# A change to a kernel

A Trainium2 kernel in Tile for eight cores. Each change is traced through the code before it is run; then its result is given, and at the end why.

## The inputs

From the reference program:

~~~python
kernel_name = 'mk_flamingo_gated_d1_seqx_r4_e34afb'
~~~

The reference program's inputs, by name, type and shape, before any split over the cores:

~~~text
x: bfloat16 [2, 1024, 256]
ctx_1024: bfloat16 [2, 77, 256]
g_xattn: bfloat16 [1]
g_ffn: bfloat16 [1]
L0_xattn_Wq: bfloat16 [256, 256]
L0_xattn_bq: bfloat16 [256]
L0_xattn_Wk: bfloat16 [256, 256]
L0_xattn_bk: bfloat16 [256]
L0_xattn_Wv: bfloat16 [256, 256]
L0_xattn_bv: bfloat16 [256]
L0_xattn_Wo: bfloat16 [256, 256]
L0_xattn_bo: bfloat16 [256]
L0_ffn_router_w: bfloat16 [8, 256]
L0_ffn_w1: bfloat16 [8, 256, 1024]
L0_ffn_b1: bfloat16 [8, 1024]
L0_ffn_w2: bfloat16 [8, 1024, 256]
L0_ffn_b2: bfloat16 [8, 256]
~~~

## The kernel

This version passes the check below. Parts that the changes do not touch are left out, as marked.

~~~python
import numpy as np
import ml_dtypes
import concourse.tile as tile
from concourse import bass, mybir
from concourse.libnrt import (
    PhysicalAddress,
    get_dma_mask_from_physical,
    logical_to_physical_core_id,
)
F32 = mybir.dt.float32
BF16 = mybir.dt.bfloat16
ALU = mybir.AluOpType
ACT = mybir.ActivationFunctionType
AX = mybir.AxisListType
NK = 77
NKP = 80
NITER = 4
CAP = 384
SL = 64
GROUPS = [list(range(8))]
PIECES = ((0, 4), (4, 8), (8, 10))
def input_shard_spec():
    return {
        "x": ("core_a", ("core_b", "hbm"), None),
        "ctx_1024": ("core_a", None, None),
    }
def _consts():
    p = np.arange(128)
    c = np.arange(128)
    ca = np.concatenate(
        [np.eye(128), (p[:, None] // 16 == np.arange(8)[None, :])], axis=1
    ).astype(ml_dtypes.bfloat16)
    cb = np.concatenate(
        [
            -np.eye(128),
            (p[:, None] % 16 == np.arange(16)[None, :]),
            (p[:, None] <= c[None, :]),
            np.tile(-64.0 * np.arange(8)[None, :], (128, 1)),
        ],
        axis=1,
    ).astype(ml_dtypes.bfloat16)
    iota = np.tile(np.arange(1, 513)[None, :], (128, 1)).astype(np.float16)
    cf = np.concatenate(
        [
            np.tile(np.arange(8)[None, :], (128, 1)),
            np.tile(64.0 * np.arange(8)[None, :], (128, 1)),
            np.tile(64.0 * np.arange(8)[None, :] + SL + 0.5, (128, 2)),
            np.full((128, 2), -0.5),
        ],
        axis=1,
    ).astype(np.float32)
    return ca, cb, iota, cf
def kernel(tc: tile.TileContext, ins: dict, outs: list) -> None:
    nc = tc.nc
    V, S, G, T, SP = nc.vector, nc.scalar, nc.gpsimd, nc.tensor, nc.sync
# ... lines 56 to 69 left out
    ):
        def bank(i, shape, dt=F32):
            return pp.tile(shape, dt, tag=f"b{i}", name=f"ps{i}")
        ca = sb.tile([128, 136], BF16, name="ca")
        cb = sb.tile([128, 280], BF16, name="cb")
        iota = sb.tile([128, 512], mybir.dt.float16, name="iota")
        cf = sb.tile([128, 34], F32, name="cf")
        ident, maskk = ca[:, 0:128], ca[:, 128:136]
        nident, ind16, tri, m64 = cb[:, 0:128], cb[:, 128:144], cb[:, 144:272], cb[:, 272:280]
        iota8, c64, lim8 = cf[:, 0:8], cf[:, 8:16], cf[:, 16:32]
        xt = sb.tile([128, 2, 256], BF16, name="xt")
        ct = sb.tile([128, 256], BF16, name="ct")
        wq = sb.tile([128, 2, 256], BF16, name="wq")
        wk = sb.tile([128, 2, 256], BF16, name="wk")
        wv = sb.tile([128, 2, 256], BF16, name="wv")
        wo = sb.tile([128, 2, 256], BF16, name="wo")
        rq = sb.tile([1, 256], BF16, name="rq")
        rk = sb.tile([1, 256], BF16, name="rk")
        rv = sb.tile([1, 256], BF16, name="rv")
        ro = sb.tile([1, 264], BF16, name="ro")
        gt = sb.tile([128, 2], BF16, name="gt")
        sm_rows = sb.tile([98, 128], BF16, name="sm_rows")
        w1 = sb.tile([128, 8, 2, 1024], BF16, name="w1")
        w2 = sb.tile([128, 8, 8, 256], BF16, name="w2")
        msk = sb.tile([1, 8], F32, name="msk")
        ones = sb.tile([128, 256], BF16, name="ones")
        neg = sb.tile([128, 128], BF16, name="neg")
        nmean = sb.tile([128, 128], BF16, name="nmean")
        mhalf = sb.tile([128, 2], F32, name="mhalf")
        kblk = sb.tile([128, 2, NKP, 16], BF16, name="kblk")
        vblk = sb.tile([128, 2, NKP, 16], BF16, name="vblk")
        ex = sb.tile([128, 2, 256], BF16, name="ex")
        onesf = sb.tile([1, 128], F32, name="onesf")
        allr = sb.tile([128, 8, 2, 256], BF16, name="allr")
        def half(name):
            return ins[name].rearrange("(k p) d -> p k d", p=128)
# ... lines 106 to 143 left out
        def stats(nm):
            st = sb.tile([128, 2, 6], F32, name=nm + "st")
            mv = sb.tile([128, 2, 2], F32, name=nm + "mv")
            ve = sb.tile([128, 2], F32, name=nm + "ve")
            rs = sb.tile([128, 2], F32, name=nm + "rs")
            return st, mv, ve, rs
        st, mv, ve, rs = stats("ln1")
        st2, mv2, ve2, rs2 = stats("ln2")
        kT1 = sb.tile([128, NK], BF16, name="kT1")
        ctT = sb.tile([128, 2, NK], BF16, name="ctT")
        ksum = sb.tile([128, 2], F32, name="ksum")
        kbar = sb.tile([128, 2, 8], BF16, name="kbar")
        xn = sb.tile([128, 2, 256], BF16, name="xn")
        xnT = sb.tile([128, 2, 256], BF16, name="xnT")
        qT = sb.tile([128, 2, 256], BF16, name="qT")
        tg = sb.tile([128, 2], F32, name="tg")
        smx = sb.tile([128, 2, 16, 7], F32, name="smx")
        mb = sb.tile([128, 2, 16], F32, name="mb")
        s7 = sb.tile([128, 2, 16], F32, name="s7")
        mx = sb.tile([128, 2, 16], F32, name="mx")
        t0 = sb.tile([128, 2, 16], F32, name="t0")
        rc = sb.tile([128, 2, 16], F32, name="rc")
        dl = sb.tile([128, 2, 8, 16], BF16, name="dl")
        R = [[sb.tile([128, b - a, 128], BF16, name=f"r{t}{a}") for a, b in PIECES] for t in range(2)]
        M = [[sb.tile([128, b - a, 128], BF16, name=f"m{t}{a}") for a, b in PIECES] for t in range(2)]
        vT = sb.tile([128, 2, NK], BF16, name="vT")
        tT = sb.tile([128, 98], BF16, name="tT")
# ... lines 171 to 173 left out
        rwc = sb.tile([128, 2, 8], BF16, name="rwc")
        woT = sb.tile([128, 2, 256], BF16, name="woT")
        wor = sb.tile([128, 2, 8], BF16, name="wor")
        sd = sb.tile([128, 2], F32, name="sd")
        lgx = sb.tile([128, 2, 8], F32, name="lgx")
        vw = sb.tile([128, 10, 264], BF16, name="vw")
        x1 = sb.tile([128, 2, 256], F32, name="x1")
        h2 = sb.tile([128, 2, 256], BF16, name="h2")
        oh = sb.tile([128, 2, 8], BF16, name="oh")
        ls = sb.tile([128, 2, 8], F32, name="ls")
        m8 = sb.tile([128, 2, 8], F32, name="m8")
        ix = sb.tile([128, 2, 8], mybir.dt.uint32, name="ix")
        ixf = sb.tile([128, 2], F32, name="ixf")
# ... lines 187 to 194 left out
        ):
            V.memset(ones[:], 1.0)
            V.memset(neg[:], -1.0 / 128)
            for blk in (kblk, vblk):
                V.memset(blk[:, 0, :, 8:16], 0.0)
                V.memset(blk[:, 1, :, 0:8], 0.0)
                V.memset(blk[:, 0, NK:, 0:8], 0.0)
                V.memset(blk[:, 1, NK:, 8:16], 0.0)
            V.memset(nmean[:], -1.0 / 256)
            warm = bank(7, [128, 256])
            def dummy(n):
                for _ in range(n):
                    T.matmul(warm[:], ones[:, :128], ones[:], start=True, stop=True)
            dummy(11)
            for t in range(2):
                V.bn_stats(st[:, t, :], xt[:, t, :])
            for t in range(2):
                V.bn_aggr(mv[:, t, :], st[:, t, :])
            V.tensor_scalar(ve[:], mv[:, :, 1], 1e-5, None, ALU.add)
            G.tensor_tensor(rs[:], ve[:], mhalf[:], ALU.pow)
# ... lines 215 to 253 left out
            V.tensor_tensor(
                kblk[:, 0, :NK, 0:8],
                kps[:, 0, :].unsqueeze(2).to_broadcast([128, NK, 8]),
                maskk.unsqueeze(1).to_broadcast([128, NK, 8]),
                ALU.mult,
            )
            G.tensor_tensor(
                kblk[:, 1, :NK, 8:16],
                kT1[:].unsqueeze(2).to_broadcast([128, NK, 8]),
                maskk.unsqueeze(1).to_broadcast([128, NK, 8]),
                ALU.mult,
            )
            xtp = bank(2, [128, 2, 2, 128], BF16)
            qps = bank(3, [128, 2, 2, 128])
            dummy(3)
            for t in range(2):
                for k in range(2):
                    T.transpose(
                        xtp[:, t, k, :], xn[:, t, k * 128 : (k + 1) * 128], ident
                    )
                S.copy(xnT[:, :, t * 128 : (t + 1) * 128], xtp[:, t])
            for m in range(2):
                T.matmul(
                    qps[:, :, m, :],
                    rq[:, m * 128 : (m + 1) * 128],
                    ones[0:1, :256],
                    start=(m == 0),
                    stop=False,
                    skip_group_check=True,
                )
            def q_proj(t):
                for m in range(2):
                    for k in range(2):
                        T.matmul(
                            qps[:, t, m, :],
                            wq[:, k, m * 128 : (m + 1) * 128],
                            xnT[:, k, t * 128 : (t + 1) * 128],
                            start=False,
                            stop=(k == 1),
                            skip_group_check=True,
                        )
                S.activation(
                    qT[:, :, t * 128 : (t + 1) * 128], qps[:, t], ACT.Copy, scale=0.25
                )
            V.tensor_reduce(ksum[:], kps[:], AX.X, ALU.add)
            for m in range(2):
                V.tensor_scalar(
                    kbar[:, m, :], maskk, ksum[:, m : m + 1], 1.0 / NK, ALU.mult, ALU.mult
                )
            SPB = ((4, 5, 3, 4), (5, 3, 4, 5))
            PB = ((0, 1, 2), (3, 4, 5))
            P = [[None] * 3, [None] * 3]
            spt = {}
            def score(t, j):
                sp_ = bank(SPB[t][j], [128, NK, 4])
                T.matmul(
                    sp_[:],
                    qT[:, j // 2, t * 128 : (t + 1) * 128],
                    kblk[:, j // 2, :NK, j * 4 : j * 4 + 4],
                    start=True,
                    stop=True,
                )
                spt[t, j] = sp_
            def red(t, j):
                V.tensor_reduce(
                    smx[:, t, j * 4 : j * 4 + 4, :],
                    spt[t, j][:].rearrange("p (j g) h -> p h g j", g=7),
                    AX.X,
                    ALU.max,
                )
            def p_scores(t, pi):
                a, b = PIECES[pi]
                pb = bank(PB[t][pi], [128, b - a, 128])
                for i in range(a, b):
                    for m in range(2):
                        T.matmul(
                            pb[:, i - a, :],
                            kblk[:, m, i * 8 : i * 8 + 8, :].rearrange("p k h -> p (k h)"),
                            qT[:, m, t * 128 : (t + 1) * 128],
                            start=(i == a and m == 0),
                            stop=False,
                            skip_group_check=True,
                        )
                P[t][pi] = pb
            mpt = []
            kwb = []
            def keep_warm(n):
                if not kwb:
                    kwb.append(bank(7, [128, 256]))
                for _ in range(n):
                    T.matmul(kwb[0][:], ones[:, :128], ones[:], start=True, stop=True)
            def mean_scores():
                mps = bank(6, [128, 2, 16])
                for t in range(2):
                    for m in range(2):
                        T.matmul(
                            mps[:, t, m * 8 : (m + 1) * 8],
                            qT[:, m, t * 128 : (t + 1) * 128],
                            kbar[:, m, :],
                            start=(t == 0 and m == 0),
                            stop=True,
                            skip_group_check=True,
                        )
                mpt.append(mps)
            def mean_bound():
                V.tensor_scalar(mb[:], mpt[0][:], 1.0 / 7 - 1.0 / NK, None, ALU.add)
            def tail1(t):
                V.tensor_reduce(mx[:, t], smx[:, t], AX.X, ALU.max)
                V.tensor_reduce(s7[:, t], smx[:, t], AX.X, ALU.add)
            def tail2(t):
                V.scalar_tensor_tensor(
                    t0[:, t], mx[:, t], 6.0 / 7, mb[:, t], ALU.subtract, ALU.max
                )
                V.scalar_tensor_tensor(
                    t0[:, t], s7[:, t], 1.0 / 7, t0[:, t], ALU.mult, ALU.max
                )
            def NT(t):
                V.tensor_scalar(
                    dl[:, t],
                    t0[:, t].unsqueeze(1).to_broadcast([128, 8, 16]),
                    1.0 / 7,
                    None,
                    ALU.subtract,
                )
            def U(t, pieces=(0, 2, 1)):
                for pi in pieces:
                    a, b = PIECES[pi]
                    for i in range(a, b):
                        T.matmul(
                            P[t][pi][:, i - a, :],
                            dl[:, t].rearrange("p k h -> p (k h)"),
                            nident,
                            start=False,
                            stop=True,
                            skip_group_check=True,
                        )
            def RA(t):
                for pi in range(2):
                    S.activation(R[t][pi][:], P[t][pi][:], ACT.Relu)
            def R2(t):
                V.tensor_scalar(R[t][2][:], P[t][2][:], 0.0, None, ALU.max)
            def MK(t, pi):
                V.tensor_scalar(M[t][pi][:], R[t][pi][:], 0.0, None, ALU.is_gt)
            smb = []
# ... lines 398 to 422 left out
            def RC(t):
                V.reciprocal(rc[:, t], smb[0][:, t, 1, :])
            def DL(t):
                V.scalar_tensor_tensor(
                    dl[:, t],
                    rc[:, t].unsqueeze(1).to_broadcast([128, 8, 16]),
                    1.0,
                    smb[0][:, t, 0, :].unsqueeze(1).to_broadcast([128, 8, 16]),
                    ALU.min,
                    ALU.mult,
                )
# ... lines 434 to 448 left out
            def small_rows():
                tps = bank(7, [128, 98], BF16)
                T.transpose(tps[:], sm_rows[:], ident[:98, :98])
                S.copy(tT[:], tps[:])
            def center():
                rps = bank(7, [128, 2, 8])
                for k in range(2):
                    T.matmul(rps[:, k, :], ident, rwT[:, :, k], start=True, stop=False)
                    T.matmul(rps[:, k, :], nmean[:], rwT[:, :, 0], start=False, stop=False)
                    T.matmul(rps[:, k, :], nmean[:], rwT[:, :, 1], start=False, stop=True)
                S.copy(rwc[:], rps[:])
            def wo_t():
                wtp = bank(7, [128, 2, 256], BF16)
                for k in range(2):
                    for m in range(2):
                        T.transpose(
                            wtp[:, k, m * 128 : (m + 1) * 128],
                            wo[:, m, k * 128 : (k + 1) * 128],
                            ident,
                        )
                S.copy(woT[:], wtp[:])
            def router_rows():
                wrp = bank(7, [128, 5, 8])
                for m in range(2):
                    for k in range(2):
                        T.matmul(
                            wrp[:, m, :],
                            woT[:, k, m * 128 : (m + 1) * 128],
                            rwc[:, k, :],
                            start=(m == 0 and k == 0),
                            stop=(k == 1),
                            skip_group_check=True,
                        )
                for t in range(2):
                    for k in range(2):
                        T.matmul(
                            wrp[:, 2 + t, :],
                            xnT[:, k, t * 128 : (t + 1) * 128],
                            rwc[:, k, :],
                            start=False,
                            stop=(k == 1),
                            skip_group_check=True,
                        )
                for k in range(2):
                    T.matmul(
                        wrp[0:1, 4, :],
                        tT[:, 96 + k : 97 + k],
                        rwc[:, k, :],
                        start=False,
                        stop=(k == 1),
                        skip_group_check=True,
                    )
                S.copy(wor[:], wrp[:, 0:2, :])
                S.copy(ro[:, 256:264], wrp[0:1, 4, :])
                for t in range(2):
                    S.activation(
                        lgx[:, t, :], wrp[:, 2 + t, :], ACT.Copy, scale=sd[:, t : t + 1]
                    )
            vwp = {}
            def vw_mm(i):
                if i % 2 == 0:
                    vwp[i] = bank(7, [128, 2, 256])
                for m in range(2):
                    T.matmul(
                        vwp[i - i % 2][:, i % 2, :],
                        vblk[:, m, i * 8 : i * 8 + 8, :].rearrange("p k h -> p (k h)"),
                        wo[:, m, :],
                        start=(m == 0),
                        stop=(m == 1),
                    )
            def vw_cp(i):
                S.copy(vw[:, i : i + 2, 0:256], vwp[i][:])
            def vw_router():
                wps = bank(7, [128, 10, 8])
                for i in range(10):
                    for m in range(2):
                        T.matmul(
                            wps[:, i, :],
                            vblk[:, m, i * 8 : i * 8 + 8, :].rearrange("p k h -> p (k h)"),
                            wor[:, m, :],
                            start=(i == 0 and m == 0),
                            stop=(m == 1),
                            skip_group_check=True,
                        )
                S.copy(vw[:, :, 256:264], wps[:])
            q_proj(0)
            q_proj(1)
            score(0, 0)
# ... lines 537 to 552 left out
            wo_t()
# ... lines 554 to 562 left out
            router_rows()
# ... lines 564 to 585 left out
            S.activation(tg[:], gt[:], ACT.Tanh)
            extra = [(lambda i=i: (vw_mm(i), vw_mm(i + 1), vw_cp(i))) for i in (2, 4, 6, 8)]
            extra.append(vw_router)
            done = [1, 0]
            t = 0
            while done[1] < NITER:
                for pi in (0, 2, 1):
                    MK(1 - t, pi)
                U(t, (0, 2))
                SUM(1 - t)
# ... lines 596 to 609 left out
            for t in range(2):
                ap_ = bank(6 + t, [128, 264])
                T.matmul(ap_[:], ones[0:1, :128], ro[:], start=True, stop=False)
                for pi in (2, 0, 1):
                    a, b = PIECES[pi]
                    for i in range(a, b):
                        kk = 80 if i == 9 else 128
                        T.matmul(
                            ap_[:],
                            R[t][pi][:kk, i - a, :],
                            vw[:kk, i, :],
                            start=False,
                            stop=(i == 7),
                        )
                V.scalar_tensor_tensor(
                    ls[:, t, :], ap_[:, 256:264], tg[:, 0:1], lgx[:, t, :], ALU.mult, ALU.add
                )
                V.max(m8[:, t, :], ls[:, t, :])
                V.max_index(ix[:, t, :], m8[:, t, :], ls[:, t, :])
                V.tensor_copy(ixf[:, t : t + 1], ix[:, t, 0:1])
                V.tensor_scalar(oh[:, t, :], iota8, ixf[:, t : t + 1], None, ALU.is_equal)
                V.scalar_tensor_tensor(
                    x1[:, t, :], ap_[:, 0:256], tg[:, 0:1], xt[:, t, :], ALU.mult, ALU.add
                )
                V.bn_stats(st2[:, t, :], x1[:, t, :])
                V.bn_aggr(mv2[:, t, :], st2[:, t, :])
                V.tensor_scalar(ve2[:, t : t + 1], mv2[:, t, 1:2], 1e-5, None, ALU.add)
                G.tensor_tensor(
                    rs2[:, t : t + 1], ve2[:, t : t + 1], mhalf[:, t : t + 1], ALU.pow
                )
        posps = bank(0, [128, 2, 8])
        T.matmul(posps[:, 0, :], neg[:], m64, start=True, stop=False, skip_group_check=True)
        T.matmul(posps[:, 1, :], neg[:], m64, start=False, stop=False, skip_group_check=True)
        T.matmul(posps[:, 0, :], tri, oh[:, 0, :], start=False, stop=True, skip_group_check=True)
        T.matmul(
            posps[:, 1, :], ones[:, :128], oh[:, 0, :], start=False, stop=False, skip_group_check=True
        )
        T.matmul(posps[:, 1, :], tri, oh[:, 1, :], start=False, stop=True, skip_group_check=True)
        cntp = bank(1, [1, 8])
        T.matmul(cntp[:], ones[:, 0:1], oh[:, 0, :], start=True, stop=False)
        T.matmul(cntp[:], ones[:, 0:1], oh[:, 1, :], start=False, stop=True)
        cnt = sb.tile([1, 8], BF16, name="cnt")
        S.copy(cnt[:], cntp[:])
        Pm = sb.tile([128, 2, 512], BF16, name="Pm")
        q1 = sb.tile([128, 2, 8], BF16, name="q1")
        q2 = sb.tile([128, 2, 8], F32, name="q2")
        ds = sb.tile([128, 2], F32, name="ds")
        V.tensor_tensor(
            q1[:], posps[:], lim8.rearrange("p (t e) -> p t e", t=2), ALU.is_le
        )
        V.tensor_tensor(q1[:], q1[:], oh[:], ALU.mult)
        for t in range(2):
            V.scalar_tensor_tensor(
                q2[:, t, :],
                posps[:, t, :],
                1.0,
                q1[:, t, :],
                ALU.mult,
                ALU.mult,
                accum_out=ds[:, t : t + 1],
            )
            V.tensor_scalar(Pm[:, t, :], iota[:], ds[:, t : t + 1], None, ALU.is_equal)
        for t in range(2):
            V.tensor_scalar(
                h2[:, t, :],
                x1[:, t, :],
                mv2[:, t, 0:1],
                rs2[:, t : t + 1],
                ALU.subtract,
                ALU.mult,
            )
        every = sb.tile([1, 8, 8], BF16, name="every")
        with tc.collective(replica_groups=GROUPS, shared_outs=[every[:]], sems=1) as cc:
            (recv,) = cc.sems
            inc = cc.remote_dma_broadcast_einops(
                every[:], cnt[:], remote_sem=recv, repeat="R p f -> S p R f"
            )
            cc.wait_inc(recv, inc, acquire=[every[:]])
        xe = sb.tile([128, 2, 512], BF16, name="xe")
        for k in range(2):
            xp = bank(2 + k, [128, 512])
            for t in range(2):
                T.matmul(
                    xp[:],
                    h2[:, t, k * 128 : (k + 1) * 128],
                    Pm[:, t, :],
                    start=(t == 0),
                    stop=(t == 1),
                )
            if k == 0:
                V.tensor_copy(xe[:, k, :], xp[:])
            else:
                S.copy(xe[:, k, :], xp[:])
        th = sb.tile([128, 2, 8], F32, name="th")
        nm = sb.tile([128, 2], F32, name="nm")
        hr = sb.tile([128, 2], F32, name="hr")
        se = sb.tile([128, 2], F32, name="se")
        pr = sb.tile([128, 2], F32, name="pr")
        V.tensor_scalar(hr[:], rs2[:], 0.5, None, ALU.mult)
        V.scalar_tensor_tensor(nm[:], m8[:, :, 0], -1.0, hr[:], ALU.mult, ALU.mult)
        for t in range(2):
            S.activation(
                th[:, t, :],
                ls[:, t, :],
                ACT.Tanh,
                bias=nm[:, t : t + 1],
                scale=hr[:, t : t + 1],
            )
        PT = sb.tile([128, 4, 256], BF16, name="PT")
        ptp = bank(4, [128, 4, 256], BF16)
        for q in range(4):
            for t in range(2):
                T.transpose(
                    ptp[:, q, t * 128 : (t + 1) * 128],
                    Pm[:, t, q * 128 : (q + 1) * 128],
                    ident,
                )
        S.copy(PT[:], ptp[:])
        yw = sb.tile([128, 4, 256], BF16, name="yw")
        def layer1(e):
            hp = bank(e % 2, [128, 8, SL])
            for f in range(8):
                for k in range(2):
                    T.matmul(
                        hp[:, f, :],
                        w1[:, e, k, f * 128 : (f + 1) * 128],
                        xe[:, k, e * SL : (e + 1) * SL],
                        start=(k == 0),
                        stop=(k == 1),
                    )
            hb = sb.tile([128, 8, SL], BF16, name=f"hb{e % 2}", bufs=2)
            V.tensor_tensor(
                hb[:],
                hp[:],
                b1T[:, e * 8 : (e + 1) * 8].unsqueeze(2).to_broadcast([128, 8, SL]),
                ALU.add,
            )
            hg = sb.tile([128, 8, SL], BF16, name=f"hg{e % 2}", bufs=2)
            S.activation(hg[:], hb[:], ACT.Gelu)
            return hg
        def layer2(q, hs):
            yp = bank(2 + (q % 2), [128, 2, 2, SL])
            for dh in range(2):
                for u in range(2):
                    for f in range(8):
                        T.matmul(
                            yp[:, dh, u, :],
                            w2[:, 2 * q + u, f, dh * 128 : (dh + 1) * 128],
                            hs[u][:, f, :],
                            start=(f == 0),
                            stop=(f == 7),
                        )
            yb = sb.tile([128, 2, 2, SL], BF16, name="yb", bufs=2)
            for dh in range(2):
                V.tensor_tensor(
                    yb[:, dh],
                    yp[:, dh],
                    b2T[:, 2 * q : 2 * q + 2, dh].unsqueeze(2).to_broadcast([128, 2, SL]),
                    ALU.add,
                )
            yt = bank(4 + (q % 2), [128, 256], BF16)
            for dh in range(2):
                T.transpose(
                    yt[:, dh * 128 : (dh + 1) * 128],
                    yb[:, dh].rearrange("p u s -> p (u s)"),
                    ident,
                )
            S.copy(yw[:, q, :], yt[:])
        prev = None
        for q in range(4):
            hs = [layer1(2 * q), layer1(2 * q + 1)]
            if prev is not None:
                layer2(q - 1, prev)
            prev = hs
        layer2(3, prev)
        em = sb.tile([1, 8, 8], F32, name="em")
        offr = sb.tile([1, 8], F32, name="offr")
        V.tensor_tensor(
            em[:], every[:], msk[:].unsqueeze(2).to_broadcast([1, 8, 8]), ALU.mult
        )
        V.tensor_reduce(offr[:], em[:].rearrange("p r e -> p e r"), AX.X, ALU.add)
        V.tensor_tensor(offr[:], offr[:], c64[0:1, :], ALU.subtract)
        offp = bank(6, [128, 8])
        T.matmul(offp[:], onesf[:], offr[:], start=True, stop=True)
        wt = sb.tile([128, 2], F32, name="wt")
        gp = sb.tile([128, 2, 8], F32, name="gp")
        g1 = sb.tile([128, 2, 8], F32, name="g1")
        g2 = sb.tile([128, 2], F32, name="g2")
        offs = sb.tile([128, 8], F32, name="offs")
        V.tensor_copy(gp[:], posps[:])
        V.tensor_copy(offs[:], offp[:])
        V.tensor_tensor(
            gp[:], gp[:], offs[:].unsqueeze(1).to_broadcast([128, 2, 8]), ALU.add
        )
        V.tensor_tensor(g1[:], gp[:], oh[:], ALU.mult)
        V.tensor_reduce(g2[:], g1[:], AX.X, ALU.add)
        V.tensor_scalar(g2[:], g2[:], CAP + 0.5, tg[:, 1:2], ALU.is_lt, ALU.mult)
        V.tensor_scalar(th[:], th[:], -1.0, 1.0, ALU.mult, ALU.add)
        V.reciprocal(th[:], th[:])
        V.tensor_reduce(se[:], th[:], AX.X, ALU.add)
        V.tensor_scalar(se[:], se[:], 2.0, -8.0, ALU.mult, ALU.add)
        V.reciprocal(pr[:], se[:])
        V.tensor_tensor(wt[:], g2[:], pr[:], ALU.mult)
        res = sb.tile([128, 2, 256], BF16, name="res")
        for t in range(2):
            cp = bank(6 + t, [128, 256])
            T.matmul(cp[:], ident, ex[:, t, :], start=True, stop=False)
            for q in range(4):
                T.matmul(
                    cp[:],
                    PT[:, q, t * 128 : (t + 1) * 128],
                    yw[:, q, :],
                    start=False,
                    stop=(q == 3),
                )
# ... lines 825 to 851 left out
~~~

## The check

Each version is built for the chip and then run in the instruction-level simulator with its race detector on. The run must end, and the outputs must be finite and agree with the reference within bounds. A version can fail by a data race, a semaphore race, a deadlock, NaN or inf, wrong values, a read of memory that it has not written, or a refusal by the build. The simulator fills memory that was never written with NaN and refuses most reads of bytes that still belong to an earlier tile. Tile gives a tile its slot at its first write; tiles of one tag take their slots in the order in which the code first writes them, while other ready work may be reordered; a deadlock over slots is found when the kernel is built.

## Change 1, to the kernel above

~~~diff
--- before.py
+++ after.py
@@ -36,6 +36,7 @@
             (p[:, None] % 16 == np.arange(16)[None, :]),
             (p[:, None] <= c[None, :]),
             np.tile(-64.0 * np.arange(8)[None, :], (128, 1)),
+            np.full((128, 8), SL + 0.5),
         ],
         axis=1,
     ).astype(ml_dtypes.bfloat16)
@@ -44,8 +45,6 @@
         [
             np.tile(np.arange(8)[None, :], (128, 1)),
             np.tile(64.0 * np.arange(8)[None, :], (128, 1)),
-            np.tile(64.0 * np.arange(8)[None, :] + SL + 0.5, (128, 2)),
-            np.full((128, 2), -0.5),
         ],
         axis=1,
     ).astype(np.float32)
@@ -71,12 +70,12 @@
         def bank(i, shape, dt=F32):
             return pp.tile(shape, dt, tag=f"b{i}", name=f"ps{i}")
         ca = sb.tile([128, 136], BF16, name="ca")
-        cb = sb.tile([128, 280], BF16, name="cb")
+        cb = sb.tile([128, 288], BF16, name="cb")
         iota = sb.tile([128, 512], mybir.dt.float16, name="iota")
-        cf = sb.tile([128, 34], F32, name="cf")
+        cf = sb.tile([128, 16], F32, name="cf")
         ident, maskk = ca[:, 0:128], ca[:, 128:136]
-        nident, ind16, tri, m64 = cb[:, 0:128], cb[:, 128:144], cb[:, 144:272], cb[:, 272:280]
-        iota8, c64, lim8 = cf[:, 0:8], cf[:, 8:16], cf[:, 16:32]
+        nident, ind16, tri, m64 = cb[:, 0:128], cb[:, 128:144], cb[:, 144:272], cb[:, 272:288]
+        iota8, c64 = cf[:, 0:8], cf[:, 8:16]
         xt = sb.tile([128, 2, 256], BF16, name="xt")
         ct = sb.tile([128, 256], BF16, name="ct")
         wq = sb.tile([128, 2, 256], BF16, name="wq")
@@ -87,6 +86,7 @@
         rk = sb.tile([1, 256], BF16, name="rk")
         rv = sb.tile([1, 256], BF16, name="rv")
         ro = sb.tile([1, 264], BF16, name="ro")
+        rog = sb.tile([1, 264], BF16, name="rog")
         gt = sb.tile([128, 2], BF16, name="gt")
         sm_rows = sb.tile([98, 128], BF16, name="sm_rows")
         w1 = sb.tile([128, 8, 2, 1024], BF16, name="w1")
@@ -157,7 +157,7 @@
         xnT = sb.tile([128, 2, 256], BF16, name="xnT")
         qT = sb.tile([128, 2, 256], BF16, name="qT")
         tg = sb.tile([128, 2], F32, name="tg")
-        smx = sb.tile([128, 2, 16, 7], F32, name="smx")
+        smx = sb.tile([128, 2, 16, 8], F32, name="smx")
         mb = sb.tile([128, 2, 16], F32, name="mb")
         s7 = sb.tile([128, 2, 16], F32, name="s7")
         mx = sb.tile([128, 2, 16], F32, name="mx")
@@ -201,6 +201,9 @@
                 V.memset(blk[:, 0, NK:, 0:8], 0.0)
                 V.memset(blk[:, 1, NK:, 8:16], 0.0)
             V.memset(nmean[:], -1.0 / 256)
+            V.memset(smx[:, :, :, 7:8], -1.0)
+            pre = sb.tile([1, 1], F32, name="pre")
+            S.activation(pre[:], ones[0:1, 0:1], ACT.Gelu)
             warm = bank(7, [128, 256])
             def dummy(n):
                 for _ in range(n):
@@ -263,29 +266,30 @@
                 maskk.unsqueeze(1).to_broadcast([128, NK, 8]),
                 ALU.mult,
             )
-            xtp = bank(2, [128, 2, 2, 128], BF16)
-            qps = bank(3, [128, 2, 2, 128])
+            xtp = [bank(2, [128, 2, 128], BF16), bank(0, [128, 2, 128], BF16)]
+            qps = [bank(3, [128, 2, 128]), bank(4, [128, 2, 128])]
             dummy(3)
             for t in range(2):
                 for k in range(2):
                     T.transpose(
-                        xtp[:, t, k, :], xn[:, t, k * 128 : (k + 1) * 128], ident
+                        xtp[t][:, k, :], xn[:, t, k * 128 : (k + 1) * 128], ident
                     )
-                S.copy(xnT[:, :, t * 128 : (t + 1) * 128], xtp[:, t])
-            for m in range(2):
-                T.matmul(
-                    qps[:, :, m, :],
-                    rq[:, m * 128 : (m + 1) * 128],
-                    ones[0:1, :256],
-                    start=(m == 0),
-                    stop=False,
-                    skip_group_check=True,
-                )
+                S.copy(xnT[:, :, t * 128 : (t + 1) * 128], xtp[t][:])
+            for t in range(2):
+                for m in range(2):
+                    T.matmul(
+                        qps[t][:, m, :],
+                        rq[:, m * 128 : (m + 1) * 128],
+                        ones[0:1, :128],
+                        start=(m == 0),
+                        stop=False,
+                        skip_group_check=True,
+                    )
             def q_proj(t):
                 for m in range(2):
                     for k in range(2):
                         T.matmul(
-                            qps[:, t, m, :],
+                            qps[t][:, m, :],
                             wq[:, k, m * 128 : (m + 1) * 128],
                             xnT[:, k, t * 128 : (t + 1) * 128],
                             start=False,
@@ -293,14 +297,14 @@
                             skip_group_check=True,
                         )
                 S.activation(
-                    qT[:, :, t * 128 : (t + 1) * 128], qps[:, t], ACT.Copy, scale=0.25
+                    qT[:, :, t * 128 : (t + 1) * 128], qps[t][:], ACT.Copy, scale=0.25
                 )
             V.tensor_reduce(ksum[:], kps[:], AX.X, ALU.add)
             for m in range(2):
                 V.tensor_scalar(
                     kbar[:, m, :], maskk, ksum[:, m : m + 1], 1.0 / NK, ALU.mult, ALU.mult
                 )
-            SPB = ((4, 5, 3, 4), (5, 3, 4, 5))
+            SPB = ((5, 6, 3, 4), (5, 3, 4, 5))
             PB = ((0, 1, 2), (3, 4, 5))
             P = [[None] * 3, [None] * 3]
             spt = {}
@@ -316,7 +320,7 @@
                 spt[t, j] = sp_
             def red(t, j):
                 V.tensor_reduce(
-                    smx[:, t, j * 4 : j * 4 + 4, :],
+                    smx[:, t, j * 4 : j * 4 + 4, 0:7],
                     spt[t, j][:].rearrange("p (j g) h -> p h g j", g=7),
                     AX.X,
                     ALU.max,
@@ -356,24 +360,22 @@
                         )
                 mpt.append(mps)
             def mean_bound():
-                V.tensor_scalar(mb[:], mpt[0][:], 1.0 / 7 - 1.0 / NK, None, ALU.add)
+                V.tensor_scalar(mb[:], mpt[0][:], 1.0 / NK, None, ALU.subtract)
             def tail1(t):
-                V.tensor_reduce(mx[:, t], smx[:, t], AX.X, ALU.max)
+                V.tensor_reduce(mx[:, t], smx[:, t, :, 0:7], AX.X, ALU.max)
                 V.tensor_reduce(s7[:, t], smx[:, t], AX.X, ALU.add)
             def tail2(t):
                 V.scalar_tensor_tensor(
-                    t0[:, t], mx[:, t], 6.0 / 7, mb[:, t], ALU.subtract, ALU.max
-                )
+                    t0[:, t], mx[:, t], 1.0, mb[:, t], ALU.subtract, ALU.max
+                )
+            def NT(t):
                 V.scalar_tensor_tensor(
-                    t0[:, t], s7[:, t], 1.0 / 7, t0[:, t], ALU.mult, ALU.max
-                )
-            def NT(t):
-                V.tensor_scalar(
                     dl[:, t],
+                    s7[:, t].unsqueeze(1).to_broadcast([128, 8, 16]),
+                    1.0 / 7,
                     t0[:, t].unsqueeze(1).to_broadcast([128, 8, 16]),
-                    1.0 / 7,
-                    None,
-                    ALU.subtract,
+                    ALU.mult,
+                    ALU.max,
                 )
             def U(t, pieces=(0, 2, 1)):
                 for pi in pieces:
@@ -517,7 +519,9 @@
                         stop=(m == 1),
                     )
             def vw_cp(i):
-                S.copy(vw[:, i : i + 2, 0:256], vwp[i][:])
+                S.activation(
+                    vw[:, i : i + 2, 0:256], vwp[i][:], ACT.Copy, scale=tg[:, 0:1]
+                )
             def vw_router():
                 wps = bank(7, [128, 10, 8])
                 for i in range(10):
@@ -530,9 +534,13 @@
                             stop=(m == 1),
                             skip_group_check=True,
                         )
-                S.copy(vw[:, :, 256:264], wps[:])
+                S.activation(vw[:, :, 256:264], wps[:], ACT.Copy, scale=tg[:, 0:1])
+                S.activation(rog[:], ro[:], ACT.Copy, scale=tg[0:1, 0:1])
+            dummy(2)
             q_proj(0)
+            dummy(1)
             q_proj(1)
+            dummy(1)
             score(0, 0)
             score(0, 1)
             score(0, 2)
@@ -550,7 +558,7 @@
             center()
             mean_bound()
             p_scores(0, 1)
-            wo_t()
+            S.activation(tg[:], gt[:], ACT.Tanh)
             score(1, 1)
             tail1(0)
             tail2(0)
@@ -560,7 +568,7 @@
             RA(0)
             red(1, 0)
             red(1, 1)
-            router_rows()
+            wo_t()
             R2(0)
             score(1, 3)
             p_scores(1, 0)
@@ -583,8 +591,8 @@
             RC(0)
             DL(0)
             R2(1)
-            S.activation(tg[:], gt[:], ACT.Tanh)
             extra = [(lambda i=i: (vw_mm(i), vw_mm(i + 1), vw_cp(i))) for i in (2, 4, 6, 8)]
+            extra.append(router_rows)
             extra.append(vw_router)
             done = [1, 0]
             t = 0
@@ -607,77 +615,144 @@
             U(1)
             RA(1)
             R2(1)
-            for t in range(2):
-                ap_ = bank(6 + t, [128, 264])
-                T.matmul(ap_[:], ones[0:1, :128], ro[:], start=True, stop=False)
-                for pi in (2, 0, 1):
+            x1p = [bank(7, [128, 264]), bank(0, [128, 264])]
+            def attn_pre(t):
+                T.matmul(
+                    x1p[t][:],
+                    ones[0:1, :128],
+                    rog[:],
+                    start=True,
+                    stop=False,
+                    skip_group_check=True,
+                )
+                T.matmul(
+                    x1p[t][:, 0:256],
+                    ident,
+                    xt[:, t, :],
+                    start=False,
+                    stop=False,
+                    skip_group_check=True,
+                )
+            def attn(t):
+                for pi in (0, 2, 1):
                     a, b = PIECES[pi]
                     for i in range(a, b):
                         kk = 80 if i == 9 else 128
                         T.matmul(
-                            ap_[:],
+                            x1p[t][:],
                             R[t][pi][:kk, i - a, :],
                             vw[:kk, i, :],
                             start=False,
                             stop=(i == 7),
-                        )
+                            skip_group_check=True,
+                        )
+            posps = bank(1, [128, 2, 16])
+            kw2 = bank(5, [128, 256])
+            q2 = sb.tile([128, 2, 8], F32, name="q2")
+            q3 = sb.tile([128, 2, 8], F32, name="q3")
+            ds = sb.tile([128, 2], F32, name="ds")
+            Pm = sb.tile([128, 2, 512], BF16, name="Pm")
+            gp = sb.tile([128, 2, 8], F32, name="gp")
+            def warm2(n):
+                for _ in range(n):
+                    T.matmul(kw2[:], ones[:, :128], ones[:], start=True, stop=True)
+            def lg(t):
+                V.tensor_tensor(ls[:, t, :], x1p[t][:, 256:264], lgx[:, t, :], ALU.add)
+            def bn(t):
+                V.bn_stats(st2[:, t, :], x1p[t][:, 0:256])
+            def aggr(t):
+                V.bn_aggr(mv2[:, t, :], st2[:, t, :])
+                G.tensor_scalar(
+                    rs2[:, t : t + 1], mv2[:, t, 1:2], 1e-5, -0.5, ALU.add, ALU.pow
+                )
+            def mxi(t):
+                V.max_index(ix[:, t, :], m8[:, t, :], ls[:, t, :])
+            def onehot(t):
+                V.tensor_tensor(
+                    oh[:, t, :], iota8, ix[:, t, 0:1].to_broadcast([128, 8]), ALU.is_equal
+                )
+            def pos(t):
+                T.matmul(
+                    posps[:, t, :], neg[:], m64, start=(t == 0), stop=False, skip_group_check=True
+                )
+                for w in range(2):
+                    dst = posps[:, t, w * 8 : w * 8 + 8]
+                    if t == 1:
+                        T.matmul(
+                            dst, ones[:, :128], oh[:, 0, :], start=False, stop=False, skip_group_check=True
+                        )
+                    T.matmul(dst, tri, oh[:, t, :], start=False, stop=True, skip_group_check=True)
+            def place(t):
+                V.tensor_copy(gp[:, t, :], posps[:, t, 0:8])
                 V.scalar_tensor_tensor(
-                    ls[:, t, :], ap_[:, 256:264], tg[:, 0:1], lgx[:, t, :], ALU.mult, ALU.add
-                )
-                V.max(m8[:, t, :], ls[:, t, :])
-                V.max_index(ix[:, t, :], m8[:, t, :], ls[:, t, :])
-                V.tensor_copy(ixf[:, t : t + 1], ix[:, t, 0:1])
-                V.tensor_scalar(oh[:, t, :], iota8, ixf[:, t : t + 1], None, ALU.is_equal)
+                    q2[:, t, :], posps[:, t, 8:16], 0.0, oh[:, t, :], ALU.is_le, ALU.mult
+                )
                 V.scalar_tensor_tensor(
-                    x1[:, t, :], ap_[:, 0:256], tg[:, 0:1], xt[:, t, :], ALU.mult, ALU.add
-                )
-                V.bn_stats(st2[:, t, :], x1[:, t, :])
-                V.bn_aggr(mv2[:, t, :], st2[:, t, :])
-                V.tensor_scalar(ve2[:, t : t + 1], mv2[:, t, 1:2], 1e-5, None, ALU.add)
-                G.tensor_tensor(
-                    rs2[:, t : t + 1], ve2[:, t : t + 1], mhalf[:, t : t + 1], ALU.pow
-                )
-        posps = bank(0, [128, 2, 8])
-        T.matmul(posps[:, 0, :], neg[:], m64, start=True, stop=False, skip_group_check=True)
-        T.matmul(posps[:, 1, :], neg[:], m64, start=False, stop=False, skip_group_check=True)
-        T.matmul(posps[:, 0, :], tri, oh[:, 0, :], start=False, stop=True, skip_group_check=True)
-        T.matmul(
-            posps[:, 1, :], ones[:, :128], oh[:, 0, :], start=False, stop=False, skip_group_check=True
-        )
-        T.matmul(posps[:, 1, :], tri, oh[:, 1, :], start=False, stop=True, skip_group_check=True)
-        cntp = bank(1, [1, 8])
-        T.matmul(cntp[:], ones[:, 0:1], oh[:, 0, :], start=True, stop=False)
-        T.matmul(cntp[:], ones[:, 0:1], oh[:, 1, :], start=False, stop=True)
-        cnt = sb.tile([1, 8], BF16, name="cnt")
-        S.copy(cnt[:], cntp[:])
-        Pm = sb.tile([128, 2, 512], BF16, name="Pm")
-        q1 = sb.tile([128, 2, 8], BF16, name="q1")
-        q2 = sb.tile([128, 2, 8], F32, name="q2")
-        ds = sb.tile([128, 2], F32, name="ds")
-        V.tensor_tensor(
-            q1[:], posps[:], lim8.rearrange("p (t e) -> p t e", t=2), ALU.is_le
-        )
-        V.tensor_tensor(q1[:], q1[:], oh[:], ALU.mult)
-        for t in range(2):
-            V.scalar_tensor_tensor(
-                q2[:, t, :],
-                posps[:, t, :],
-                1.0,
-                q1[:, t, :],
-                ALU.mult,
-                ALU.mult,
-                accum_out=ds[:, t : t + 1],
-            )
-            V.tensor_scalar(Pm[:, t, :], iota[:], ds[:, t : t + 1], None, ALU.is_equal)
-        for t in range(2):
-            V.tensor_scalar(
-                h2[:, t, :],
-                x1[:, t, :],
-                mv2[:, t, 0:1],
-                rs2[:, t : t + 1],
-                ALU.subtract,
-                ALU.mult,
-            )
+                    q3[:, t, :],
+                    gp[:, t, :],
+                    1.0,
+                    q2[:, t, :],
+                    ALU.mult,
+                    ALU.mult,
+                    accum_out=ds[:, t : t + 1],
+                )
+            def onehot_slots(t):
+                V.tensor_scalar(Pm[:, t, :], iota[:], ds[:, t : t + 1], None, ALU.is_equal)
+            def norm(t):
+                V.tensor_scalar(
+                    h2[:, t, :],
+                    x1p[t][:, 0:256],
+                    mv2[:, t, 0:1],
+                    rs2[:, t : t + 1],
+                    ALU.subtract,
+                    ALU.mult,
+                )
+                S.copy(x1[:, t, :], x1p[t][:, 0:256])
+            xp = [bank(3, [128, 512]), bank(4, [128, 512])]
+            def dispatch(t):
+                for k in range(2):
+                    T.matmul(
+                        xp[k][:],
+                        h2[:, t, k * 128 : (k + 1) * 128],
+                        Pm[:, t, :],
+                        start=(t == 0),
+                        stop=(t == 1),
+                        skip_group_check=True,
+                    )
+            cntp = bank(2, [1, 8])
+            cnt = sb.tile([1, 8], BF16, name="cnt")
+            attn_pre(0)
+            attn_pre(1)
+            attn(0)
+            lg(0)
+            V.max(m8[:, 0, :], ls[:, 0, :])
+            bn(0)
+            mxi(0)
+            aggr(0)
+            onehot(0)
+            attn(1)
+            pos(0)
+            warm2(2)
+            lg(1)
+            V.max(m8[:, 1, :], ls[:, 1, :])
+            bn(1)
+            mxi(1)
+            place(0)
+            onehot(1)
+            aggr(1)
+            pos(1)
+            T.matmul(cntp[:], ones[:, 0:1], oh[:, 0, :], start=True, stop=False)
+            T.matmul(cntp[:], ones[:, 0:1], oh[:, 1, :], start=False, stop=True)
+            S.copy(cnt[:], cntp[:])
+            onehot_slots(0)
+            norm(0)
+            warm2(3)
+            dispatch(0)
+            place(1)
+            onehot_slots(1)
+            norm(1)
+            warm2(2)
+            dispatch(1)
         every = sb.tile([1, 8, 8], BF16, name="every")
         with tc.collective(replica_groups=GROUPS, shared_outs=[every[:]], sems=1) as cc:
             (recv,) = cc.sems
@@ -686,20 +761,10 @@
             )
             cc.wait_inc(recv, inc, acquire=[every[:]])
         xe = sb.tile([128, 2, 512], BF16, name="xe")
-        for k in range(2):
-            xp = bank(2 + k, [128, 512])
-            for t in range(2):
-                T.matmul(
-                    xp[:],
-                    h2[:, t, k * 128 : (k + 1) * 128],
-                    Pm[:, t, :],
-                    start=(t == 0),
-                    stop=(t == 1),
-                )
-            if k == 0:
-                V.tensor_copy(xe[:, k, :], xp[:])
-            else:
-                S.copy(xe[:, k, :], xp[:])
+        for c in range(2):
+            cs = slice(c * 256, (c + 1) * 256)
+            V.tensor_copy(xe[:, 0, cs], xp[0][:, cs])
+            S.copy(xe[:, 1, cs], xp[1][:, cs])
         th = sb.tile([128, 2, 8], F32, name="th")
         nm = sb.tile([128, 2], F32, name="nm")
         hr = sb.tile([128, 2], F32, name="hr")
@@ -716,18 +781,18 @@
                 scale=hr[:, t : t + 1],
             )
         PT = sb.tile([128, 4, 256], BF16, name="PT")
-        ptp = bank(4, [128, 4, 256], BF16)
-        for q in range(4):
+        def transpose_slots(q):
+            ptp = bank(5 + q % 2, [128, 256], BF16)
             for t in range(2):
                 T.transpose(
-                    ptp[:, q, t * 128 : (t + 1) * 128],
+                    ptp[:, t * 128 : (t + 1) * 128],
                     Pm[:, t, q * 128 : (q + 1) * 128],
                     ident,
                 )
-        S.copy(PT[:], ptp[:])
+            S.copy(PT[:, q, :], ptp[:])
         yw = sb.tile([128, 4, 256], BF16, name="yw")
         def layer1(e):
-            hp = bank(e % 2, [128, 8, SL])
+            hp = bank(1 + e % 2, [128, 8, SL])
             for f in range(8):
                 for k in range(2):
                     T.matmul(
@@ -748,7 +813,7 @@
             S.activation(hg[:], hb[:], ACT.Gelu)
             return hg
         def layer2(q, hs):
-            yp = bank(2 + (q % 2), [128, 2, 2, SL])
+            yp = bank(3 + (q % 2), [128, 2, 2, SL])
             for dh in range(2):
                 for u in range(2):
                     for f in range(8):
@@ -767,7 +832,7 @@
                     b2T[:, 2 * q : 2 * q + 2, dh].unsqueeze(2).to_broadcast([128, 2, SL]),
                     ALU.add,
                 )
-            yt = bank(4 + (q % 2), [128, 256], BF16)
+            yt = bank(5 + (q % 2), [128, 256], BF16)
             for dh in range(2):
                 T.transpose(
                     yt[:, dh * 128 : (dh + 1) * 128],
@@ -780,6 +845,7 @@
             hs = [layer1(2 * q), layer1(2 * q + 1)]
             if prev is not None:
                 layer2(q - 1, prev)
+            transpose_slots(q)
             prev = hs
         layer2(3, prev)
         em = sb.tile([1, 8, 8], F32, name="em")
@@ -789,14 +855,12 @@
         )
         V.tensor_reduce(offr[:], em[:].rearrange("p r e -> p e r"), AX.X, ALU.add)
         V.tensor_tensor(offr[:], offr[:], c64[0:1, :], ALU.subtract)
-        offp = bank(6, [128, 8])
+        offp = bank(7, [128, 8])
         T.matmul(offp[:], onesf[:], offr[:], start=True, stop=True)
         wt = sb.tile([128, 2], F32, name="wt")
-        gp = sb.tile([128, 2, 8], F32, name="gp")
         g1 = sb.tile([128, 2, 8], F32, name="g1")
         g2 = sb.tile([128, 2], F32, name="g2")
         offs = sb.tile([128, 8], F32, name="offs")
-        V.tensor_copy(gp[:], posps[:])
         V.tensor_copy(offs[:], offp[:])
         V.tensor_tensor(
             gp[:], gp[:], offs[:].unsqueeze(1).to_broadcast([128, 2, 8]), ALU.add
@@ -812,7 +876,7 @@
         V.tensor_tensor(wt[:], g2[:], pr[:], ALU.mult)
         res = sb.tile([128, 2, 256], BF16, name="res")
         for t in range(2):
-            cp = bank(6 + t, [128, 256])
+            cp = bank(7 * (1 - t), [128, 256])
             T.matmul(cp[:], ident, ex[:, t, :], start=True, stop=False)
             for q in range(4):
                 T.matmul(
~~~

### Trace

1. The diff in order.
- `_consts`: `cb` gains 8 columns of 64.5. `cf` loses `lim8` and the two -0.5 columns.
- Tiles: `cb` [128,288], `cf` [128,16], `m64` 16 wide, new `rog`, `smx` 8 wide with a memset of column 7, new `pre`.
- `xtp`/`qps` become two tiles each (banks 2, 0 / 3, 4). `SPB[0]` becomes (5,6,3,4).
- Threshold code: `mean_bound`, `tail1`, `tail2`, `NT`.
- `vw_cp`/`vw_router` scale by `tg`. `rog` is made, and extra `dummy` calls appear.
- Order: `tg` earlier, `wo_t` later, `router_rows` into `extra`.
- The attention tail is split into `x1p` (banks 7, 0), `posps` (1), `kw2` (5), `xp` (3, 4) and `cntp` (2).
- `xe` in halves, `transpose_slots` (5, 6), `hp` (1, 2), `yp` (3, 4), `yt` (5, 6), `offp` 7, `cp` 7 then 0.

2. Constants. `cb` has 128+16+128+8+8 = 288 columns, matching the tile. `m64 = cb[:, 272:288]` holds -64e and then 64.5. `neg` is -1/128, so the product over 128 rows is 64e in columns 0–7 and -64.5 in columns 8–15. 64.5 needs 8 significant bits, so bf16 holds it exactly. The old test was 64e+count <= 64e+64.5; the new one is count-64.5 <= 0. They agree.

3. `cf` is 16 wide and the two remaining slices end at 16. Does `mhalf` still get -0.5? It is a tile of its own, still read by `G.tensor_tensor(rs[:], ve[:], mhalf[:], ALU.pow)`. Its writer is not printed, and no printed line reads `cf[:, 32:34]`. This stays an unseen point.

4. Threshold arithmetic. Formerly max(mx-6/7, mean+1/7-1/77, s7/7) minus 1/7, which is max(mx-1, mean-1/77, (s7-1)/7). Now column 7 of `smx` is -1.0, so the sum over 8 is s7-1, and `NT` takes max((s7-1)/7, t0) with t0 = max(mx-1, mb) and mb = mean-1/77. These are identical. `tail1` takes the max over `0:7` only and `red` writes `0:7`, so the pad survives, and the memset precedes its readers.

5. `qps` split. For each t, m=0 has start=True and m=1 has start=False in the same bank. The PSUM page of the Trainium skill says `first_mm` clears the bank's bits and a later matmul overwrites where they are clear; the m=1 columns are therefore overwritten, then accumulated. Width 128 matches `ones[0:1, :128]`.

6. Early banks. `xtp[1]` in bank 0 is followed there by `P[0][0]`, first written later by `p_scores`. Could `kps` sit in one of these banks while `tensor_reduce(ksum, kps)` comes later in the code? That reduce needs only `kps`, and the printed V work before it does not need `xtp` or `qps`, so a wait for its slot would end. Scores: (0,2) on bank 3 follows `qps[0]`, (0,3) on 4 follows `qps[1]`, and both are read by `q_proj`. (0,1) on bank 6 comes before `mps`; its reduce needs nothing from `mps`.

7. `dummy` writes the old `warm` tile in bank 7. Is another bank 7 tile first written before the last new call? Between `dummy(3)` and `score(0, 0)` every line is printed, and only definitions, projections and reductions appear. `small_rows`, `center` and the rest follow. No slot cycle.

8. `tg`. `vw_cp` now reads `tg[:, 0:1]`. `S.activation(tg[:], gt[:], ACT.Tanh)` now stands after `p_scores(0, 1)`, ahead of `wo_t` and of the `extra` list. A `vw_cp(0)` in lines left out would matter only if it preceded that point; those lines are not judged.

9. `router_rows` needs `woT`, `rwc`, `tT` and `xnT`. `wo_t` is at the former place of `router_rows`, so it precedes. In `extra`, `router_rows` comes before `vw_router`, which reads `wor` and then makes `rog` from `ro` including columns 256:264. The list grows from 5 to 6. `done = [1, 0]` with alternating t gives, if each trip advances one side, trips raising done[1], done[0], done[1] and so on, with done[1] = 4 at trip 7. Six entries fit one per trip; the popping line is left out.

10. `x1p`. The row matmul over 264 columns starts the bank, `ident` times `xt` adds to 0:256, then pieces (0,2,1) run i = 0–3, 8, 9, 4–7; the last is i=7, matching `stop`. 264 fp32 are 1056 bytes, within one bank. Scaling `vw` and `rog` by `tg` replaces the multiplication after the sum: logits = tg*(router part)+`lgx`, and x1 = tg*attention+x. Only bf16 rounding differs.

11. Slots at the tail, first writes in code order.
- Bank 7: last extra, or `kwb`, then `x1p[0]`.
- Bank 0: `P[0][0]`, then `x1p[1]`. The only U after the loop is `U(1)`, so `P[0]` is done.
- Bank 1: `P[0][1]`, then `posps`, then `hp`.
- Bank 5: `P[1][2]` read by `R2(1)`, then `kw2`, whose last write is before `dispatch(1)`, then `ptp` for q=0.
- Banks 3, 4: `P[1]`, `xp`, `yp`.
- Bank 2: `P[0][2]`, `cntp`, `hp`.
No older tile is touched after a newer one of its tag in the printed code. `cp` t=0 in bank 7 follows `offp`, which `offs` has read; t=1 in bank 0 follows `x1p[1]`, read by `norm(1)`.

12. `posps` flags. t=0 starts the bank; t=1 begins with start=False on columns 16–31, whose bits are clear, so it overwrites. For w = 0, 1 the triangle lands on 8 columns each; t=1 adds the count of t=0 with `ones`. `place(0)` reads the bank before `pos(1)` writes it, and same-bank accesses of two engines within the tile are ordered by the framework.

13. Operands. `lg`, `bn`, `place` and `norm` each have at most one PSUM tensor, as the PSUM page requires of VectorE; `q3` works from the SBUF copy `gp`. `G.tensor_scalar` reads only `mv2`, in SBUF. Is uint32 `ix` beside fp32 `iota8` legal? The VectorE page says integers are converted to fp32 and are exact below 2^24; the values are 0–7. A builder rule about mixed dtypes is not shown.

14. Remaining reads. `x1` is still written, by `S.copy` in `norm`. `gp` is filled for both t by `place` before the offset addition. `q2`, `ds` and `Pm` precede their readers. `PT[:, q, :]` is written for q = 0–3 before `cp`. `yt` in trip q uses bank 5+(q-1)%2 and `ptp` 5+q%2, each copied out. `xe` halves cover all 512 columns of both k.

15. Weighing. No printed line gives a fault. The riskiest new access is `rog` and the router columns of `vw` after the move into `extra`, closed by `extra.append(router_rows)` before `extra.append(vw_router)`. Doubt remains over `mhalf`'s unseen writer and the mixed-dtype compare. The forecast is a pass.

Verdict before the run: it passes the check (chance of passing: 77 in 100).

### Result

The version was refused by the build.

~~~text
AssertionError: tensor_scalar on nc.gpsimd: op0=add and op1=pow must each be one of bypass, add, subtract, mult, max, min, is_equal, is_gt, is_ge, is_le, is_lt, the Pool engine's TENSOR_SCALAR op set (neuron-cc: NCC_IXCG966 "Instruction engine check failed (Pool)"; a bit-vector op pair is a Vector-engine-only form there, NCC_IBIR766). not_equal and the bit-vector ops run on nc.vector.tensor_scalar; divide, pow, mod and abs_max on neither engine's tensor_scalar
~~~

## Trying a fix

The message names a `tensor_scalar` on `nc.gpsimd` with op0=add and op1=pow. The only printed line of that form is the new one in `aggr(t)`: `G.tensor_scalar(rs2[:, t : t + 1], mv2[:, t, 1:2], 1e-5, -0.5, ALU.add, ALU.pow)`. `add` is in the Pool engine's listed set and `pow` is not, so the build stops before anything runs. The message rules `pow` out of Vector's `tensor_scalar` too, so changing the engine alone is no cure. A repair must supply (variance + 1e-5)^-0.5 in permitted forms. The kernel that passed did this with a Vector add of 1e-5 into `ve2` and a Pool `tensor_tensor` with `mhalf`; the first normalisation still does so with `ve` and `rs`. Only `aggr` needs it, and it serves both values of `t`.

~~~diff
--- before.py
+++ after.py
@@ -663,6 +663,7 @@
             def aggr(t):
                 V.bn_aggr(mv2[:, t, :], st2[:, t, :])
-                G.tensor_scalar(
-                    rs2[:, t : t + 1], mv2[:, t, 1:2], 1e-5, -0.5, ALU.add, ALU.pow
+                V.tensor_scalar(ve2[:, t : t + 1], mv2[:, t, 1:2], 1e-5, None, ALU.add)
+                G.tensor_tensor(
+                    rs2[:, t : t + 1], ve2[:, t : t + 1], mhalf[:, t : t + 1], ALU.pow
                 )
             def mxi(t):
~~~

Both replacement instructions stood in the version that passed, and `ve2` and `mhalf` are still allocated, so the refusal should go and `rs2` keeps its value. They add no tile and no bank. The build stopped early, so a later fault may be hidden: `mhalf`'s writer is not printed, and the comparison of uint32 `ix` with fp32 `iota8` and the slot order inside the partly printed loop are untested. A pass remains more likely. Chance of passing: 80 in 100.

The patched version passed the check.

The run confirms the cause: with `rs2` made by the two instructions again, the version builds and passes; the patched version was not run on a chip. The patch cures the fault for the check, since the refused operation is gone rather than hidden. It gives up one part of the change, the single-instruction `rs2` without `ve2` and `mhalf`, and keeps the rest. No other printed line needs the same mend.

## Why change 1 failed

The rule comes from the message: the op set of `tensor_scalar` belongs to the engine, and a pair with an op outside it is refused when the instruction is built, whatever the operands or their order. What protected these lines before the change was the form: `pow` stood in a `G.tensor_tensor` with the exponent in a tile, and only the addition of 1e-5 was a `tensor_scalar`, on Vector.

On a chip. The build refuses this version, so no program exists and nothing reaches a chip.

The trace in hindsight. Step 13 stopped short, and for that reason "No printed line gives a fault" in step 15 is false. Step 13 says "`G.tensor_scalar` reads only `mv2`, in SBUF", which tests where the operand lies and never whether the two ops are legal on Pool. The printed code gave a hint: both printed uses of `pow` in the passing kernel, for `rs` and for `rs2`, are a `G.tensor_tensor` against a tile `mhalf`, while the 1e-5 is added by a separate `V.tensor_scalar`. A two-op scalar form would have spared `ve2` and `mhalf`, so that detour deserved a question. Step 1 also passes over the replacement inside "The attention tail is split".

The doubts in step 15 were misplaced. The patched version passed with the compare of `iota8` against uint32 `ix` unchanged, and with `mhalf` read again for `rs2` although `cf` has lost its two -0.5 columns.

Step 7 also rests on a false statement: between `dummy(3)` and `score(0, 0)` not every line is printed, since lines 398 to 422 and 434 to 448 are left out there. Its conclusion of no slot cycle held, since the patched version builds with the same `dummy` calls.

To carry over. When a change puts an ALU op into a `tensor_scalar`, check each op against the issuing engine's op set for that instruction as well as the operands' memory: by the message `pow` is in neither Pool's nor Vector's, though `G.tensor_tensor` with `pow` builds here.
